# A change to a kernel

A Trainium2 kernel in raw Bass. Each change is traced through the code before it is run; then its result is given, and at the end why.

## The kernel

This version passes the check below. Parts that the changes do not touch are left out, as marked.

~~~python
from contextlib import ExitStack
import numpy as np
import concourse.bass as bass
from concourse import mybir
F32 = mybir.dt.float32
F32R = mybir.dt.float32r
BF16 = mybir.dt.bfloat16
I32 = mybir.dt.int32
ALU = mybir.AluOpType
ACT = mybir.ActivationFunctionType
AX = mybir.AxisListType
P = 128
BATCH, SEQ, H = 32, 64, 256
NH, HD = 16, 16
CC, CHD = 128, 8
INTER = 688
N_TOK = BATCH * SEQ
TILES = 2
GT = TILES * P
GROUPS = N_TOK // GT
HC = H // P
REST = P // 2
JWS = [min(P, INTER - REST - j0) for j0 in range(0, INTER - REST, P)] + [REST]
NJ = len(JWS)
J0 = np.cumsum([0] + JWS).tolist()
PAIRS = NH // 2
EPS = 1e-6
NEG = -1.0e30
RG = 32
C_ID, C_H16, C_H8, C_CAUS, C_BLK, C_ROPE, C_IOTA, C_NEXT, C_END = np.cumsum(
    [0, P, 2, 4, SEQ, P, 2 * HD, 1, 1]).tolist()
def shape_constants():
    c = np.zeros((P, C_END), np.float32)
    row = np.arange(P)
# ... lines 35 to 42 left out
    c[:SEQ, C_ROPE:C_ROPE + HD] = np.tile(np.cos(freq), (1, 2))
# ... lines 44 to 47 left out
def xattn_kernel(nc, d, out):
    ctx = ExitStack()
    with ctx:
        def sb(name, shape, dt=F32):
            return ctx.enter_context(nc.sbuf_tensor(name, shape, dt))
# ... lines 53 to 58 left out
        w_cq = sb("w_cq", [P, HC, CC])
        w_ckv = sb("w_ckv", [P, 2 * CC])
        w_cdense = sb("w_cdense", [P, H])
        w_mem = sb("w_mem", [P, HC, CC])
# ... lines 63 to 65 left out
        w_norm = sb("w_norm", [P, H])
        ln = sb("ln", [P, 3, HC])
# ... lines 68 to 73 stand in the diff
        route = sb("route", [P, N_TOK], BF16)
# ... lines 75 to 81 stand in the diff
        ctxT_a = sb("ctxT_a", [P, GT])
        ss = sb("ss", [P, 4, TILES])
# ... lines 84 to 90 stand in the diff
        pT = [kT[t][:, :].rearrange("p (a q) -> p a q", a=PAIRS) for t in range(TILES)]
        vb = [sb(f"vb{t}", [P, 2, PAIRS, 2, HD + 1]) for t in range(TILES)]
# ... lines 93 to 99 stand in the diff
        h1T = [qT[t][:, 2:4, :] for t in range(TILES)]
        cattT = [qT[t][:, 2, :] for t in range(TILES)]
# ... lines 102 to 106 left out
        hid = [sb(f"hid_{s}", [P, NJ, GT], F32R) for s in ("hi", "lo")]
        h3 = [sb(f"h3_{t}", [P, H]) for t in range(TILES)]
        h3m = [sb(f"h3m{t}", [P, 2 * H]) for t in range(TILES)]
        h3T = [h3m[t][:, 0:H].rearrange("p (c q) -> p c q", c=HC) for t in range(TILES)]
# ... lines 111 to 125 left out
        xyz = [ctx.enter_context(nc.psum_tensor(f"xyz{t}", [P, 3, 512], F32)) for t in range(TILES)]
        xy = [xyz[t][:, 0:2, :] for t in range(TILES)]
        yz = [xyz[t][:, 1:3, :].rearrange("p b (a w) -> p (b a) w", w=P) for t in range(TILES)]
        X = [xy[t][:, 0, :] for t in range(TILES)]
        Y = [xy[t][:, 1, :] for t in range(TILES)]
        Z = [xyz[t][:, 2, :] for t in range(TILES)]
        B = [ctx.enter_context(nc.psum_tensor(f"b_ps{t}", [P, 512], F32)) for t in range(TILES)]
        C = [B[1], B[0]]
        names = """ld_cst ld_pos ld_types ld_type0 type0_step last_ready route0_ready ld_ln ld_wa ld_wb ld_x ld_xT ld_ca ld_cb ld_bias ld_norm
# ... lines 135 to 143 stand in the diff
            zb_ready tz_ready gm_ready fused_ready ss4 r4v r4 out_ready""".split()
# ... lines 145 to 162 stand in the diff
            eng.tensor_scalar(ap, ap.bitcast(I32), 1.0, None, ALU.is_equal).then_inc(step, 1)
            eng.wait_ge(step, count)
            hot = ap.rearrange("p (b s) -> p b s", s=SEQ)
            eng.tensor_tensor(route[:, t0:t1].rearrange("p (b s) -> p b s", s=SEQ)[:, :, 0:SEQ - 1],
                              hot[:, :, 0:SEQ - 1], hot[:, :, 1:SEQ], ALU.mult).then_inc(done, 1)
        def half(n, t, b):
            return 4 * n + 2 * t + b + 1
        def first(n):
            return isinstance(n, int) and n == 0
# ... lines 172 to 180 left out
        for g, nm in enumerate(("gate", "up")):
            for e, k in enumerate("vl"):
                for c in range(HC):
                    cols = slice(g * INTER, (g + 1) * INTER)
# ... lines 185 to 193 left out
        def staged(k):
            _, _, hi, _, rows, cols = split[k]
            raw = stage[k % NSTAGE][0:rows, 0:cols]
            return raw if len(hi.shape) == 2 else raw.rearrange("p (j n) -> p j n", n=H)
        stored = [sem(f"stored{t}") for t in range(TILES)]
# ... lines 199 to 214 stand in the diff
            miT:0 mlp:0 hid:0 mlp:1 hid:1 mlp:2 mlp:3 hid:2 hid:3 mlp:4 hid:4 mlp:5 hid:5 down:0 down:1 h3T:0 h3T:1
            hw:0 hw:1 mscore:0 mscore:1 attnT:0 attnT:1 gate:0 gate:1"""
        STAGE_B = "miT mlp hid down h3T hw mscore attnT gate".split()
        def run(eng, steps):
            def one(order, a, b, more=True):
                for name, i in [s.split(":") for s in order.split()]:
                    ahead = name.startswith("next_")
                    name = name.removeprefix("next_")
                    if name in steps and (more or not ahead):
                        steps[name](b if name in STAGE_B else a + 1 if ahead else a, int(i))
            one(FIRST, 0, None)
            one(STEADY, 1, 0)
            with eng.Fori(2, GROUPS - 1) as n:
                one(STEADY, n, n - 1)
            one(STEADY, GROUPS - 1, GROUPS - 2, more=False)
            one(LAST, None, GROUPS - 1)
# ... lines 231 to 301 left out
        def _(act):
            def wsplit(n, k):
                _, norm, hi, _, _, _ = split[k]
                if k == 0:
                    act.wait_ge(S["ld_ln"], 16)
# ... lines 307 to 313 stand in the diff
                    act.wait_ge(S["v_ps"], 2 * n)
                act.activation(xs[1][0][:, :, :], xT[:, :, :], ACT.Copy).then_inc(S["xh_ready"], 1)
            def xsq(n, t):
                act.wait_ge(S["ld_x"], 16 * n + 16)
                if not first(n):
                    act.wait_ge(S["h2_ready"], tl(n, t) - 2)
                square_sum(x_sb[:, t, :], h1[t][:, :], 0, t, S["ssx"])
            def rope_v(n, t):
                act.wait_ge(S["v_ps"], tl(n, t))
                act.wait_ge(S["r1"], tl(n, t))
                v = Y[t][:, 0:H].rearrange("p (a e k) -> p a e k", e=2, k=HD)
                for b in range(2):
                    rows = slice(b * SEQ, (b + 1) * SEQ)
                    for e in range(2):
                        act.activation(vb[t][e * SEQ:(e + 1) * SEQ, b, :, e, 0:HD], v[rows, :, e, :], ACT.Copy,
# ... lines 329 to 335 stand in the diff
                    act.activation(E[t][:, b * 512:(b + 1) * 512], E[t][:, b * 512:(b + 1) * 512], ACT.Exp,
                                   scale=HD ** -0.5).then_inc(S["exp_ready"], 1)
            def probT(n, t):
                act.wait_ge(S["pT_psx"], tl(n, t))
                act.activation(pT[t][:, 0:4, :], X[t].rearrange("p (a q) -> p a q", a=4), ACT.Copy).then_inc(S["pT_readyx"], 1)
# ... lines 341 to 346 stand in the diff
            def h1T_(n, t):
# ... lines 348 to 371 stand in the diff
            def cctxT(n, t):
                act.wait_ge(S["cattT_ps"], tl(n, t))
                act.activation(cattT[t], Y[t][:, 0:CC], ACT.Copy).then_inc(S["cattT_ready"], 1)
            def cdense(n, t):
                act.wait_ge(S["h2_ready"], tl(n, t))
                square_sum(h2[t][:, :], att[t][:, :], 2, t, S["ss2"])
            def miT(n, t):
                act.wait_ge(S["miT_ps"], n + 1)
# ... lines 380 to 382 left out
            def mlp(n, j):
# ... lines 384 to 399 left out
            def hw(n, t):
# ... lines 401 to 405 left out
            def fold(n, t):
                act.wait_ge(S["fold_ps"], 1)
                act.activation(w_memT[:, H:2 * H], B[0][:, 0:H], ACT.Copy).then_inc(S["fold_ready"], 1)
            def mscore(n, t):
                act.wait_ge(S["mmax"], tl(n, t))
                act.activation(mw[t], C[t][:, 0:P], ACT.Exp, bias=mm[:, t, 0:1], accum_out=mm[:, t, 1:2]).then_inc(S["mexp"], 1)
                act.activation(mpg[t][:, :], C[t][:, H:2 * H], ACT.Copy).then_inc(S["mpg_ready"], 1)
            def attnT(n, t):
                act.wait_ge(S["mwT_ps"], tl(n, t))
                act.activation(mwT[t][:, :], C[t][:, P:2 * P], ACT.Copy).then_inc(S["mwT_ready"], 1)
            def gate(n, t):
                act.wait_ge(S["zb_ready"], tl(n, t))
                act.activation(z[t][:, :], z[t][:, :], ACT.Tanh, scale=0.5).then_inc(S["tz_ready"], 1)
# ... lines 419 to 425 stand in the diff
            def first_routes(n, t):
                dve.wait_ge(S["last_ready"], 1)
                dve.wait_ge(S["ld_type0"], 16)
                make_route(dve, 0, S["type0_step"], S["route0_ready"])
# ... lines 430 to 435 stand in the diff
                dve.tensor_copy(pos_f[0], pos_i).then_inc(S["pos_step"], 1)
                dve.wait_ge(S["pos_step"], 1)
                dve.tensor_scalar(pos_f[1], pos_f[0], 0.0, float(SEQ), ALU.is_lt, ALU.mult).then_inc(S["pos_step"], 1)
                dve.wait_ge(S["pos_step"], 2)
                dve.tensor_tensor(pos_f[2], pos_f[0], pos_f[1], ALU.add).then_inc(S["pos_step"], 1)
                dve.wait_ge(S["pos_step"], 3)
                dve.tensor_scalar(pos_f[0], pos_f[2], 0.0, float(SEQ - 1), ALU.max, ALU.min).then_inc(S["pos_step"], 1)
                dve.wait_ge(S["pos_step"], 4)
                dve.tensor_scalar(pos_f[1], pos_f[0], cst[0:SEQ, C_IOTA:C_IOTA + 1], None, ALU.is_equal).then_inc(S["hot_ready"], 1)
            def table(n, t):
# ... lines 446 to 448 left out
            def route_t_step(n, t):
                dve.wait_ge(S["ld_types_t"], 16)
                dve.tensor_scalar(hot_t[:, :, :], types_t[:, :, :], 1.0, None, ALU.is_equal).then_inc(S["route_t_step"], 1)
# ... lines 452 to 458 left out
            def wsplit(n, k):
# ... lines 460 to 476 left out
            def xsplit(n, t):
# ... lines 478 to 485 left out
            def xsq(n, t):
                dve.wait_ge(S["r1"], tl(n, t))
                dve.tensor_scalar(rope_r[:, t, :], rope[:, :], rstd[:, 0, t:t + 1], None, ALU.mult).then_inc(S["roper"], 1)
            def rope_q(n, t):
# ... lines 490 to 493 left out
                qk = X[t].rearrange("p (h d) -> p h d", d=HD)
                straight = E[t][:, 0:2 * H].rearrange("p (h d) -> p h d", d=HD)
                turned = E[t][:, 2 * H:4 * H].rearrange("p (h d) -> p h d", d=HD)
                hd2 = HD // 2
                def table(a, b):
                    return rope_r[:, t, a:b].unsqueeze(1).to_broadcast([P, 2 * NH, b - a])
                dve.tensor_tensor(straight, qk, table(0, HD), ALU.mult).then_inc(S["rope_a"], 1)
# ... lines 501 to 519 stand in the diff
                    heads = slice(b * PAIRS, (b + 1) * PAIRS)
                    dve.wait_ge(s_ps, half(n, t, b))
                    dve.tensor_reduce(mx[:, t, heads], s, AX.X, ALU.max).then_inc(max_ready, 1)
                    dve.wait_ge(max_ready, half(n, t, b))
                    dve.tensor_tensor(E[t][:, b * 512:(b + 1) * 512].rearrange("p (h k) -> p h k", k=SEQ), s,
                                      mx[:, t, heads].unsqueeze(2).to_broadcast([P, PAIRS, SEQ]), ALU.subtract).then_inc(sub_ready, 1)
            def score(n, t):
                max_sub(t, n, S["s_ps"], S["max_ready"], S["sub_ready"])
            def probT(n, t):
                dve.wait_ge(S["pT_psy"], tl(n, t))
                dve.tensor_copy(pT[t][:, 4:8, :], Y[t].rearrange("p (a q) -> p a q", a=4)).then_inc(S["pT_ready"], 1)
            def normed(n, t, hd, pv_ps, rec_ready, done):
                o = yz[t][:, :, 0:4 * (hd + 1)].rearrange("p a (b e d) -> p b a e d", b=2, e=2)
                dve.wait_ge(pv_ps, tl(n, t))
                for b in range(2):
                    rows = slice(b * SEQ, (b + 1) * SEQ)
                    dve.reciprocal(rec[rows, t, :].rearrange("p (a e) -> p a e", e=2), o[rows, b, :, :, hd]).then_inc(rec_ready, 1)
                for b in range(2):
                    rows = slice(b * SEQ, (b + 1) * SEQ)
# ... lines 539 to 542 left out
            def pv(n, t):
                normed(n, t, HD, S["pv_ps"], S["rec_ready"], S["att_ready"])
            def routed_add(out_, ps, rest, n, t, mid, done):
                dve.scalar_tensor_tensor(out=out_, in0=ps[:, 0:H], scalar=route_t[:, 0, bass.ds(2 * n + t, 1)], in1=rest,
                                         op0=ALU.mult, op1=ALU.add).then_inc(mid, 1)
                dve.wait_ge(mid, tl(n, t))
                dve.scalar_tensor_tensor(out=out_, in0=ps[:, H:2 * H], scalar=route_t[:, 1, bass.ds(2 * n + t, 1)], in1=out_,
                                         op0=ALU.mult, op1=ALU.add).then_inc(done, 1)
            def ctxT(n, t):
# ... lines 552 to 575 stand in the diff
                dve.wait_ge(S["cpT_psy"], tl(n, t))
                dve.tensor_copy(pT[t][:, 4:8, :], Y[t].rearrange("p (a q) -> p a q", a=4)).then_inc(S["cpT_ready"], 1)
            def cpv(n, t):
                normed(n, t, CHD, S["cpv_ps"], S["crec"], S["catt_ready"])
            def cdense(n, t):
                dve.wait_ge(S["cdense_ps"], tl(n, t))
                if not first(n):
                    dve.wait_ge(S["h3_ready"], tl(n, t) - 2)
                dve.tensor_tensor(h2[t][:, :], X[t][:, 0:H], h1[t][:, :], ALU.add).then_inc(S["h2_ready"], 1)
            def mi_(n, t):
                dve.wait_ge(S["r3"], tl(n, t))
                dve.tensor_scalar(mi[t][:, :], h2[t][:, :], rstd[:, 2, t:t + 1], None, ALU.mult).then_inc(S["mi_ready"], 1)
            def miT(n, t):
# ... lines 589 to 596 left out
            def mlp(n, j):
# ... lines 598 to 607 left out
            def down(n, t):
# ... lines 609 to 612 left out
            def mscore(n, t):
# ... lines 614 to 620 left out
            def gate(n, t):
# ... lines 622 to 628 left out
                dve.scalar_tensor_tensor(out=z[t][:, :], in0=z[t][:, :], scalar=1.0, in1=C[t][:, 0:H],
                                         op0=ALU.add, op1=ALU.mult).then_inc(S["gm_ready"], 1)
                dve.wait_ge(S["gm_ready"], tl(n, t))
                dve.wait_ge(S["mhalf"], tl(n, t))
                dve.scalar_tensor_tensor(out=h3[t][:, :], in0=z[t][:, :], scalar=mm[:, t, 3:4], in1=h3[t][:, :],
                                         op0=ALU.mult, op1=ALU.add).then_inc(S["fused_ready"], 1)
# ... lines 635 to 642 stand in the diff
            pool.dma_start(type_parts[0][0].bitcast(I32), d["types"][0, 0:GT].partition_broadcast(P)).then_inc(S["ld_type0"], 16)
            for k in range(2):
                pool.dma_start(pos_i[:, k * SEQ:(k + 1) * SEQ], d["pos"][0, :].partition_broadcast(SEQ)).then_inc(S["ld_pos"], 16)
# ... lines 646 to 669 stand in the diff
                pool.tensor_tensor(s[0][1][:, :, :], s[1][1][:, :, :].bitcast(F32), m, ALU.mult).then_inc(v_ready, 1)
            def routes(n, k):
                pool.wait_ge(S["ld_types"], 16 * (len(type_parts) - 1))
                make_route(pool, k, S["type_step"], S["route_ready"])
            def xsplit(n, t):
                if first(n):
# ... lines 676 to 680 left out
            def xsq(n, t):
                if not first(n):
                    pool.wait_ge(S["vb_ready"], 4 * (tl(n, t) - 2))
                inv_rms(0, t, n, S["ssx"], S["r1v"], S["r1"])
# ... lines 685 to 700 stand in the diff
                inv_rms(2, t, n, S["ss2"], S["r3v"], S["r3"])
            def miT(n, t):
                route_v_lo(n, ms, S["ml_ready"], S["mv_lo"])
            def hid_lo(n, j):
                pool.wait_ge(S["hid_hi"], NJ * n + j + 1)
                pool.tensor_tensor(hid[1][0:JWS[j], j, :], th[j % 2][0:JWS[j], :], hid[0][0:JWS[j], j, :].bitcast(F32),
                                   ALU.subtract).then_inc(S["hid_lo"], 1)
            def hw(n, t):
                if first(n):
                    pool.wait_ge(S["ld_bias"], 16)
                pool.wait_ge(S["g1_ready"], tl(n, t))
# ... lines 712 to 718 stand in the diff
                (sh, sl), (mh, ml) = stationary, moving
                pe.matmul(o, sh, mh, start=start, stop=False)
                pe.matmul(o, sh, ml, start=False, stop=False)
                return pe.matmul(o, sl, mh, start=False, stop=stop)
            def table(n, t):
                pe.wait_ge(S["ld_cst"], 16)
                pe.wait_ge(S["hot_ready"], 1)
                pe.matmul(Z[0][:, 0:2 * HD], pos_f[1], cst[0:SEQ, C_ROPE:C_ROPE + 2 * HD], start=True, stop=True).then_inc(S["rope_ps"], 1)
            def qkv(n, t):
                cols = slice(t * P, (t + 1) * P)
# ... lines 729 to 735 stand in the diff
                    for e in range(2):
                        if e == 1:
                            pe.wait_ge(S["xs_hi"], n + 1)
                        for c in range(HC):
                            for s in range(2):
                                pe.matmul(o, xs[e][0][:, c, cols], w_qkv[s][:, e, c, a:b], start=(e == 0 and c == 0 and s == 0), stop=False)
                    pe.wait_ge(S["xs_lo"], n + 1)
                    for e in range(2):
# ... lines 744 to 783 stand in the diff
                        pe.wait_ge(exp_ready, half(n, t, a // 4))
                    last = pe.transpose(xy[t][:, a // 4, (a % 4) * P:(a % 4 + 1) * P], E[t][:, a * P:(a + 1) * P], ident)
                    if a == 3:
                        last.then_inc(psx, 1)
                last.then_inc(psy, 1)
            def probT(n, t):
# ... lines 790 to 796 stand in the diff
                pe.wait_ge(S["pT_readyx"], tl(n, t))
                pe.wait_ge(S["pT_ready"], tl(n, t))
                apply(t, HD, S["pv_ps"])
            def ctxT(n, t):
                pe.wait_ge(S["att_ready"], half(n, t, 1))
# ... lines 802 to 807 stand in the diff
                    pe.wait_ge(S["wsplit_lo"], N_DENSE)
                for c in range(HC):
                    last = split_product(X[t], [attT[t][s][:, c, :] for s in range(2)],
                                         [w_dense[s][:, c, :, :].rearrange("p e n -> p (e n)") for s in range(2)],
                                         start=(c == 0), stop=(c == HC - 1))
# ... lines 813 to 841 stand in the diff
                pe.wait_ge(S["cpT_readyx"], tl(n, t))
                pe.wait_ge(S["cpT_ready"], tl(n, t))
                apply(t, CHD, S["cpv_ps"])
            def cctxT(n, t):
                pe.wait_ge(S["catt_ready"], half(n, t, 1))
                pe.transpose(Y[t][:, 0:CC], att[t][:, 0:CC], ident).then_inc(S["cattT_ps"], 1)
            def cdense(n, t):
                pe.wait_ge(S["cattT_ready"], tl(n, t))
                pe.matmul(X[t][:, 0:H], cattT[t], w_cdense[:, :], start=True, stop=True).then_inc(S["cdense_ps"], 1)
            def miT(n, t):
                for t in range(TILES):
                    pe.wait_ge(S["mi_ready"], tl(n, t))
                    for c in range(HC):
                        last = pe.transpose(Z[1][:, c * GT + t * P:c * GT + (t + 1) * P], mi[t][:, c * P:(c + 1) * P], ident)
                last.then_inc(S["miT_ps"], 1)
            def mlp(n, j):
# ... lines 858 to 890 left out
            def h3T_(n, t):
                pe.wait_ge(S["h3_ready"], tl(n, t))
                for c in range(HC):
                    last = pe.transpose(C[t][:, c * P:(c + 1) * P], h3[t][:, c * P:(c + 1) * P], ident)
                pe.wait_ge(S["ld_cb"], 16 * n + 16)
                pe.matmul(C[t][:, H:2 * H], ctxT_b[:, t * P:(t + 1) * P], w_memT[:, 0:H], start=True, stop=True).then_inc(S["h3T_ps"], 1)
            def hw(n, t):
# ... lines 898 to 900 left out
                for c in range(HC):
                    last = pe.matmul(C[t][:, H:2 * H], h3T[t][:, c, :], w_gate[:, c, :], start=(c == 0), stop=(c == HC - 1))
                last.then_inc(S["hw_ps"], 1)
            def fold(n, t):
                pe.wait_ge(S["ld_wb"], 16 * 4)
                for c in range(HC):
                    last = pe.matmul(B[0][:, 0:H], w_mem[:, c, :], w_gate2[:, c, :], start=(c == 0), stop=(c == HC - 1))
                last.then_inc(S["fold_ps"], 1)
                pe.wait_ge(S["fold_ready"], 1)
            def mscore(n, t):
# ... lines 911 to 915 left out
            def attnT(n, t):
                pe.wait_ge(S["mexp"], tl(n, t))
                pe.wait_ge(S["mpg_ready"], tl(n, t))
                pe.transpose(C[t][:, P:2 * P], mw[t], ident).then_inc(S["mwT_ps"], 1)
            def gate(n, t):
# ... lines 921 to 928 stand in the diff
    from concourse.bass_utils import run_bass_kernel_spmd
# ... lines 930 to 953 left out
~~~

## The check

Each version is built for the chip and then run in the instruction-level simulator with its race detector on. The run must end, and the outputs must be finite and agree with the reference within bounds. A version can fail by a data race, a semaphore race, a deadlock, NaN or inf, wrong values, a read of memory that it has not written, or a refusal by the build. The simulator fills memory that was never written with NaN and refuses most reads of bytes that still belong to an earlier tile.

## Change 1, to the kernel above

~~~diff
--- before.py
+++ after.py
@@ -68,6 +68,7 @@
         cst = sb("cst", [P, C_END])
         ident = cst[:, C_ID:C_ID + P]
         ident_h = sb("ident_h", [P, P], BF16)
+        ident_q = sb("ident_q", [P, 2, SEQ], BF16)
         causal_h = sb("causal_h", [P, 8, SEQ], BF16)
         block_h = sb("block_h", [P, P], BF16)
         rope = sb("rope", [P, 2 * HD])
@@ -75,7 +76,7 @@
         types_t = sb("types_t", [P, 2, TILES * GROUPS], I32)
         hot_t = sb("hot_t", [P, 2, TILES * GROUPS])
         route_t = sb("route_t", [P, 2, TILES * GROUPS])
-        pow_eps = sb("pow_eps", [P, 2])
+        pow_eps = sb("pow_eps", [P, 3])
         x_sb = sb("x_sb", [P, TILES, H])
         xT = sb("xT", [P, HC, GT])
         xs = [[sb(f"xs_{e}{s}", [P, HC, GT], F32R) for s in ("hi", "lo")] for e in "vl"]
@@ -84,7 +85,7 @@
         var = sb("var", [P, 4, TILES])
         rstd = sb("rstd", [P, 4, TILES])
         rope_r = sb("rope_r", [P, TILES, 2 * HD])
-        qkz = [sb(f"qkz{t}", [P, 8, P]) for t in range(TILES)]
+        qk = [sb(f"qk{t}", [P, 2 * H]) for t in range(TILES)]
         qT = [sb(f"qT{t}", [P, 4, P]) for t in range(TILES)]
         kT = [sb(f"kT{t}", [P, 16 * SEQ]) for t in range(TILES)]
         E = [sb(f"E{t}", [P, NH * SEQ]) for t in range(TILES)]
@@ -93,7 +94,6 @@
         mx = sb("mx", [P, TILES, NH])
         rec = sb("rec", [P, TILES, NH])
         att = [sb(f"att{t}", [P, H]) for t in range(TILES)]
-        kc = att
         attT = [[sb(f"attT{t}_{s}", [P, HC, P], F32R) for s in ("hi", "lo")] for t in range(TILES)]
         h1 = [sb(f"h1_{t}", [P, H]) for t in range(TILES)]
         mi = att
@@ -135,9 +135,9 @@
             wsplit_hi wsplit_lo cst_ready pos_step hot_ready rope_ps rope_ready zeroed type_step route_ready ld_types_t
             route_t_step route_t_ready small_ready cq_ready
             xh_ready xl_ready xv_hi xv_lo xs_hi xs_lo ssx r1v r1 roper
-            qk_ps v_ps rope_a rope_b qkz_a_ready qkz_b_ready vb_ready q_ps k_ps qT_ready kc_ready kTa_ready kT_ready s_ps max_ready sub_ready exp_ready
+            qk_ps v_ps rope_a rope_b qr_ready kr_ready vb_ready q_ps k_ps qT_ready kTa_ready kT_ready sa_ps s_ps max_ready sub_ready exp_ready
             pT_psx pT_psy pT_readyx pT_ready pv_ps rec_ready att_ready attT_ps attT_hi attT_lo dense_ps h1a h1_ready ss1 r2v r2
-            h1T_ps h1T_ready cq_ps ckv_ps cq_ev ck_ev cvb_ready cQ_ps cK_ps cqT_ready ckc_ready ckTa_ready ckT_ready cs_ps cmax csub cexp
+            h1T_ps h1T_ready cq_ps ckv_ps cvb_ready cqT_ready ckT_ready csa_ps cs_ps cmax csub cexp
             cpT_psx cpT_psy cpT_readyx cpT_ready cpv_ps crec catt_ready cattT_ps cattT_ready cdense_ps h2_ready ss2 r3v r3 mi_ready
             miT_ps mh_ready ml_ready mv_hi mv_lo ms_hi ms_lo gu_ps th_ready up_ready gt_ready hid_ready hid_hi hid_lo down_ps h3a h3_ready h3T_ps h3T_ready
             hw_ps hw_ready g1_ready g1b_ready mpg_ready fold_ps fold_ready ms_ps mmax mexp mrec mhalf mwT_ps mwT_ready gate_ps
@@ -145,18 +145,15 @@
         S = {n: sem(n) for n in names}
         def tl(n, t):
             return 2 * n + t + 1
-        def add_turned(eng, t, b, done):
-            rows = slice(b * SEQ, (b + 1) * SEQ)
-            eng.tensor_tensor(qkz[t][rows, :, b * SEQ:(b + 1) * SEQ],
-                              E[t][rows, 0:2 * H].rearrange("p (g c) -> p g c", g=8),
-                              E[t][rows, 2 * H:4 * H].rearrange("p (g c) -> p g c", g=8), ALU.add).then_inc(done, 1)
-        def expand(eng, t, groups, g0, g1, done):
-            heads = NH // groups // 2
+        def add_turned(eng, t, part, done):
+            cols = slice(part * H, (part + 1) * H)
+            eng.tensor_tensor(qk[t][:, cols], E[t][:, cols], E[t][:, 2 * H + part * H:2 * H + (part + 1) * H], ALU.add).then_inc(done, 1)
+        def expand(eng, t, kT_ps, heads, g0, g1, done):
             mask = cst[:, C_H16:C_H16 + 2] if heads == 2 else cst[:, C_H8:C_H8 + 4]
             shape = [P, g1 - g0, heads, SEQ]
-            eng.tensor_tensor(kT[t][:, g0 * heads * SEQ:g1 * heads * SEQ].rearrange("p (g h k) -> p g h k", g=g1 - g0, h=heads),
-                              kc[t][:, g0 * SEQ:g1 * SEQ].rearrange("p (g k) -> p g k", g=g1 - g0).unsqueeze(2).to_broadcast(shape),
-                              mask.unsqueeze(1).unsqueeze(3).to_broadcast(shape), ALU.mult).then_inc(done, 1)
+            return eng.tensor_tensor(kT[t][:, g0 * heads * SEQ:g1 * heads * SEQ].rearrange("p (g h k) -> p g h k", g=g1 - g0, h=heads),
+                                     kT_ps[:, g0 * SEQ:g1 * SEQ].rearrange("p (g k) -> p g k", g=g1 - g0).unsqueeze(2).to_broadcast(shape),
+                                     mask.unsqueeze(1).unsqueeze(3).to_broadcast(shape), ALU.mult).then_inc(done, 1)
         def make_route(eng, k, step, done):
             ap, t0, t1 = type_parts[k]
             count = max(k, 1)
@@ -199,16 +196,16 @@
         wload = [sem(f"wload{k}") for k in range(NSTAGE)]
         FIRST = """
             first_routes:0 wsplit:0 xsplit:0 pos:0 table:0 wsplit:1 wsplit:2 wsplit:3 wsplit:4 route_t:0 wsplit:5
-            xsq:0 qkv:0 xsq:1 rope:0 routes:1 qkT:0 wsplit:6 qkv:1 rope:1 score:0 qkT:1 wsplit:7 wsplit:8 wsplit:9
-            wsplit:10 routes:2 probT:0 score:1 pv:0 ctxT:0 probT:1 wsplit:11 wsplit:12 routes:3 wsplit:13 dense:0
-            pv:1 h1T:0 routes:4 wsplit:14 ctxT:1 cproj:0 wsplit:15 cqkT:0 wsplit:16 wsplit:17 routes:5 routes:6
-            cscore:0 dense:1 fold:0 h1T:1 cproj:1 cprobT:0 cqkT:1 wsplit:18 cscore:1 cpv:0 cprobT:1 wsplit:19
+            xsq:0 qkv:0 xsq:1 rope:0 routes:1 qkT:0 wsplit:6 qkv:1 rope:1 score_a:0 qkT:1 score:0 wsplit:7 wsplit:8 wsplit:9
+            wsplit:10 routes:2 probT:0 score_a:1 pv:0 score:1 ctxT:0 probT:1 wsplit:11 wsplit:12 routes:3 wsplit:13 dense:0
+            pv:1 h1T:0 routes:4 wsplit:14 ctxT:1 cproj:0 wsplit:15 wsplit:16 wsplit:17 routes:5 routes:6
+            cscore_a:0 dense:1 cscore:0 fold:0 h1T:1 cproj:1 cprobT:0 wsplit:18 cscore_a:1 cpv:0 cscore:1 cprobT:1 wsplit:19
             cctxT:0 next_xsplit:0 cdense:0 cpv:1 wsplit:20 next_qkv:0 mi:0 next_xsq:0 cctxT:1 next_rope:0 cdense:1
             next_xsq:1 next_qkv:1 wsplit:21 mi:1 next_rope:1"""
         STEADY = """
-            miT:0 qkT:0 qkT:1 mlp:0 score:0 mlp:1 probT:0 hid:0 hid:1 mlp:2 pv:0 hid:2 mlp:3 hid:3 score:1 ctxT:0
-            mlp:4 probT:1 dense:0 pv:1 hid:4 h1T:0 next_xsplit:0 mlp:5 cproj:0 hid:5 ctxT:1 down:0 cqkT:0 dense:1
-            h3T:0 cscore:0 h1T:1 down:1 cprobT:0 cproj:1 hw:0 cqkT:1 h3T:1 mscore:0 cscore:1 cpv:0 hw:1 cprobT:1
+            miT:0 qkT:0 qkT:1 mlp:0 score_a:0 mlp:1 score:0 probT:0 hid:0 hid:1 mlp:2 pv:0 hid:2 mlp:3 hid:3 score_a:1 ctxT:0 score:1
+            mlp:4 probT:1 dense:0 pv:1 hid:4 h1T:0 next_xsplit:0 mlp:5 cproj:0 hid:5 ctxT:1 down:0 dense:1
+            h3T:0 cscore_a:0 h1T:1 cscore:0 down:1 cprobT:0 cproj:1 hw:0 h3T:1 mscore:0 cscore_a:1 cpv:0 cscore:1 hw:1 cprobT:1
             attnT:0 cctxT:0 mscore:1 cdense:0 gate:0 cpv:1 next_xsq:0 mi:0 next_qkv:0 cctxT:1 attnT:1 next_rope:0
             cdense:1 gate:1 mi:1 next_xsq:1 next_qkv:1 next_rope:1"""
         LAST = """
@@ -307,7 +304,7 @@
                 act.wait_ge(wload[k % NSTAGE], 16 * (k // NSTAGE + 1))
                 act.activation(hi, staged(k), ACT.Copy, scale=ln[:, norm[0], norm[1]:norm[1] + 1] if norm else 1.0).then_inc(S["wsplit_hi"], 1)
             def square_sum(src, scratch, k, t, done):
-                act.activation(scratch, src, ACT.Square, scale=H ** -0.5, accum_out=ss[:, k, t:t + 1]).then_inc(done, 1)
+                act.activation(scratch, src, ACT.Square, scale=((CHD if k == 1 else 1) / H) ** 0.5, accum_out=ss[:, k, t:t + 1]).then_inc(done, 1)
             def xsplit(n, t):
                 act.wait_ge(S["ld_xT"], 16 * n + 16)
                 if not first(n):
@@ -329,7 +326,7 @@
                                        scale=rstd[rows, 0, t:t + 1]).then_inc(S["vb_ready"], 1)
             def qkT(n, t):
                 act.wait_ge(S["q_ps"], tl(n, t))
-                act.activation(qT[t][:, :, :], Z[t][:, :].rearrange("p (g q) -> p g q", g=4), ACT.Copy).then_inc(S["qT_ready"], 1)
+                act.activation(qT[t][:, 0:2, :], Y[t][:, 0:H].rearrange("p (c q) -> p c q", c=HC), ACT.Copy).then_inc(S["qT_ready"], 1)
             def score(n, t):
                 for b in range(2):
                     act.wait_ge(S["sub_ready"], half(n, t, b))
@@ -341,6 +338,12 @@
             def ctxT(n, t):
                 act.wait_ge(S["attT_ps"], tl(n, t))
                 act.activation(attT[t][0][:, :, :], Y[t][:, 0:H].rearrange("p (c q) -> p c q", c=HC), ACT.Copy).then_inc(S["attT_hi"], 1)
+                act.wait_ge(S["ckT_ready"], tl(n, t))
+                v = Z[t][:, P:P + CC].rearrange("p (a e k) -> p a e k", e=2, k=CHD)
+                for b in range(2):
+                    rows = slice(b * SEQ, (b + 1) * SEQ)
+                    for e in range(2):
+                        act.activation(vb[t][e * SEQ:(e + 1) * SEQ, b, :, e, HD - CHD:HD], v[rows, :, e, :], ACT.Copy).then_inc(S["cvb_ready"], 1)
             def dense(n, t):
                 act.wait_ge(S["h1_ready"], tl(n, t))
                 square_sum(h1[t][:, :], att[t][:, :], 1, t, S["ss1"])
@@ -348,24 +351,14 @@
                 act.wait_ge(S["h1T_ps"], tl(n, t))
                 act.activation(h1T[t][:, :, :], Z[t][:, 0:H].rearrange("p (c q) -> p c q", c=HC), ACT.Copy).then_inc(S["h1T_ready"], 1)
             def cproj(n, t):
-                act.wait_ge(S["ckv_ps"], tl(n, t))
-                for b in range(2):
-                    rows = slice(b * SEQ, (b + 1) * SEQ)
-                    act.activation(qkz[t][rows, 2:4, b * SEQ:(b + 1) * SEQ],
-                                   X[t][rows, 0:CC].rearrange("p (g c) -> p g c", g=2), ACT.Copy).then_inc(S["ck_ev"], 1)
-                v = X[t][:, CC:2 * CC].rearrange("p (a e k) -> p a e k", e=2, k=CHD)
-                for b in range(2):
-                    rows = slice(b * SEQ, (b + 1) * SEQ)
-                    for e in range(2):
-                        act.activation(vb[t][e * SEQ:(e + 1) * SEQ, b, :, e, HD - CHD:HD], v[rows, :, e, :], ACT.Copy).then_inc(S["cvb_ready"], 1)
-            def cqkT(n, t):
-                act.wait_ge(S["cQ_ps"], tl(n, t))
-                act.activation(qT[t][:, 0:2, :], Z[t][:, 0:2 * P].rearrange("p (g q) -> p g q", g=2), ACT.Copy).then_inc(S["cqT_ready"], 1)
+                act.wait_ge(S["cq_ps"], tl(n, t))
+                act.activation(qT[t][:, 0, :], Y[t][:, 0:CC], ACT.Copy).then_inc(S["cqT_ready"], 1)
             def cscore(n, t):
+                act.wait_ge(S["r2"], tl(n, t))
                 for b in range(2):
                     act.wait_ge(S["csub"], half(n, t, b))
                     act.activation(E[t][:, b * 512:(b + 1) * 512], E[t][:, b * 512:(b + 1) * 512], ACT.Exp,
-                                   scale=CHD ** -0.5).then_inc(S["cexp"], 1)
+                                   scale=rstd[:, 1, t:t + 1]).then_inc(S["cexp"], 1)
             def cprobT(n, t):
                 act.wait_ge(S["cpT_psx"], tl(n, t))
                 act.activation(pT[t][:, 0:4, :], X[t].rearrange("p (a q) -> p a q", a=4), ACT.Copy).then_inc(S["cpT_readyx"], 1)
@@ -419,7 +412,7 @@
                 act.wait_ge(S["fused_ready"], tl(n, t))
                 square_sum(h3[t][:, :], z[t][:, :], 3, t, S["ss4"])
             run(act, dict(wsplit=wsplit, xsplit=xsplit, rope=rope_v, qkT=qkT, score=score, probT=probT, ctxT=ctxT, dense=dense, h1T=h1T_,
-                          cproj=cproj, cqkT=cqkT, cscore=cscore, cprobT=cprobT, cctxT=cctxT, cdense=cdense, miT=miT, mlp=mlp,
+                          cproj=cproj, cscore=cscore, cprobT=cprobT, cctxT=cctxT, cdense=cdense, miT=miT, mlp=mlp,
                           hid=hid_hi, h3T=h3T_, hw=hw, fold=fold, mscore=mscore, attnT=attnT, gate=gate, xsq=xsq))
         @block.vector
         def _(dve):
@@ -430,6 +423,8 @@
             def pos_step(n, t):
                 dve.wait_ge(S["ld_cst"], 16)
                 dve.tensor_copy(ident_h[:, :], ident).then_inc(S["cst_ready"], 1)
+                dve.tensor_tensor(ident_q[:, :, :], ident[:, 0:SEQ].unsqueeze(1).to_broadcast([P, 2, SEQ]),
+                                  ident[:, SEQ:P].unsqueeze(1).to_broadcast([P, 2, SEQ]), ALU.add).then_inc(S["cst_ready"], 1)
                 dve.tensor_copy(causal_h[:, :, :], cst[:, C_CAUS:C_CAUS + SEQ].unsqueeze(1).to_broadcast([P, 8, SEQ])).then_inc(S["cst_ready"], 1)
                 dve.tensor_copy(block_h[:, :], cst[:, C_BLK:C_BLK + P]).then_inc(S["cst_ready"], 1)
                 dve.wait_ge(S["ld_pos"], 32)
@@ -501,19 +496,14 @@
                 dve.tensor_tensor(turned[:, :, 0:hd2], qk[:, :, hd2:HD], table(HD, HD + hd2), ALU.mult).then_inc(S["rope_b"], 1)
                 dve.tensor_tensor(turned[:, :, hd2:HD], qk[:, :, 0:hd2], table(HD + hd2, 2 * HD), ALU.mult).then_inc(S["rope_b"], 1)
                 dve.wait_ge(S["rope_b"], 4 * n + 2 * t + 2)
-                add_turned(dve, t, 1, S["qkz_b_ready"])
-            def compact(t, groups, done):
-                dve.tensor_reduce(kc[t][:, 0:groups * SEQ].rearrange("p (g k) -> p g k", g=groups),
-                                  Y[t][:, 0:groups * P].rearrange("p (g b k) -> p g k b", g=groups, b=2), AX.X, ALU.add).then_inc(done, 1)
+                dve.wait_ge(S["rope_a"], tl(n, t))
+                add_turned(dve, t, 1, S["kr_ready"])
             def qkT(n, t):
                 dve.wait_ge(S["k_ps"], tl(n, t))
                 if not first(n):
-                    dve.wait_ge(S["miT_ps"], n)
-                compact(t, 4, S["kc_ready"])
-                dve.wait_ge(S["kc_ready"], tl(n, t))
-                if not first(n):
                     dve.wait_ge(S["cpv_ps"], tl(n, t) - 2)
-                expand(dve, t, 4, 0, 2, S["kTa_ready"])
+                expand(dve, t, Z[t], 2, 0, 2, S["kTa_ready"])
+                expand(dve, t, Z[t], 2, 2, 4, S["kT_ready"])
             def max_sub(t, n, s_ps, max_ready, sub_ready):
                 for b in range(2):
                     s = xy[t][:, b, :].rearrange("p (h k) -> p h k", k=SEQ)
@@ -552,24 +542,13 @@
                 dve.wait_ge(S["attT_hi"], tl(n, t))
                 dve.tensor_tensor(attT[t][1][:, :, :], Y[t][:, 0:H].rearrange("p (c q) -> p c q", c=HC),
                                   attT[t][0][:, :, :].bitcast(F32), ALU.subtract).then_inc(S["attT_lo"], 1)
+                dve.wait_ge(S["ckv_ps"], tl(n, t))
+                expand(dve, t, Z[t], 4, 0, 2, S["ckT_ready"])
             def dense(n, t):
                 dve.wait_ge(S["dense_ps"], tl(n, t))
                 if not first(n):
                     dve.wait_ge(S["h2_ready"], tl(n, t) - 2)
                 routed_add(h1[t][:, :], X[t], x_sb[:, t, :], n, t, S["h1a"], S["h1_ready"])
-            def cproj(n, t):
-                dve.wait_ge(S["cq_ps"], tl(n, t))
-                dve.wait_ge(S["r2"], tl(n, t))
-                for b in range(2):
-                    rows = slice(b * SEQ, (b + 1) * SEQ)
-                    dve.tensor_scalar(qkz[t][rows, 0:2, b * SEQ:(b + 1) * SEQ],
-                                      Y[t][rows, 0:CC].rearrange("p (g c) -> p g c", g=2),
-                                      rstd[rows, 1, t:t + 1], None, ALU.mult).then_inc(S["cq_ev"], 1)
-            def cqkT(n, t):
-                dve.wait_ge(S["cK_ps"], tl(n, t))
-                compact(t, 2, S["ckc_ready"])
-                dve.wait_ge(S["ckc_ready"], tl(n, t))
-                expand(dve, t, 2, 0, 1, S["ckTa_ready"])
             def cscore(n, t):
                 max_sub(t, n, S["cs_ps"], S["cmax"], S["csub"])
             def cprobT(n, t):
@@ -635,8 +614,8 @@
                 dve.wait_ge(S["r4"], tl(n, t))
                 dve.scalar_tensor_tensor(out=z[t][:, :], in0=h3[t][:, :], scalar=rstd[:, 3, t:t + 1], in1=w_norm[:, :],
                                          op0=ALU.mult, op1=ALU.mult).then_inc(S["out_ready"], 1)
-            run(dve, dict(first_routes=first_routes, pos=pos_step, table=table, route_t=route_t_step, wsplit=wsplit, xsplit=xsplit, rope=rope_q, qkT=qkT, score=score, probT=probT, pv=pv, ctxT=ctxT, dense=dense, cproj=cproj,
-                          cqkT=cqkT, cscore=cscore, cprobT=cprobT, cpv=cpv, cdense=cdense, mi=mi_, miT=miT, mlp=mlp, down=down,
+            run(dve, dict(first_routes=first_routes, pos=pos_step, table=table, route_t=route_t_step, wsplit=wsplit, xsplit=xsplit, rope=rope_q, qkT=qkT, score=score, probT=probT, pv=pv, ctxT=ctxT, dense=dense,
+                          cscore=cscore, cprobT=cprobT, cpv=cpv, cdense=cdense, mi=mi_, miT=miT, mlp=mlp, down=down,
                           mscore=mscore, attnT=attnT, gate=gate, xsq=xsq))
         @block.gpsimd
         def _(pool):
@@ -646,24 +625,24 @@
             pool.memset(route[:, SEQ - 1:N_TOK:SEQ], 0.0).then_inc(S["last_ready"], 1)
             pool.memset(pow_eps[:, 0:1], -0.5).then_inc(S["small_ready"], 1)
             pool.memset(pow_eps[:, 1:2], EPS).then_inc(S["small_ready"], 1)
-            pool.wait_ge(S["small_ready"], 2)
+            pool.memset(pow_eps[:, 2:3], CHD * EPS).then_inc(S["small_ready"], 1)
+            pool.wait_ge(S["small_ready"], 3)
             for t in range(TILES):
-                pool.memset(qkz[t][:, :, :], 0.0).then_inc(S["zeroed"], 1)
                 pool.memset(vb[t][:, :, :, :, :], 0.0).then_inc(S["zeroed"], 1)
-            pool.wait_ge(S["zeroed"], 2 * TILES)
+            pool.wait_ge(S["zeroed"], TILES)
             for t in range(TILES):
                 for e in range(2):
                     rows = slice(e * SEQ, (e + 1) * SEQ)
                     pool.memset(vb[t][rows, :, :, e, HD:HD + 1], 1.0).then_inc(S["zeroed"], 1)
-                    pool.wait_ge(S["zeroed"], 2 * TILES + 2 * t + e + 1)
+                    pool.wait_ge(S["zeroed"], TILES + 2 * t + e + 1)
             def inv_rms(k, t, n, sums, mid, done):
                 pool.wait_ge(sums, tl(n, t))
-                pool.tensor_tensor(var[:, k, t:t + 1], ss[:, k, t:t + 1], pow_eps[:, 1:2], ALU.add).then_inc(mid, 1)
+                pool.tensor_tensor(var[:, k, t:t + 1], ss[:, k, t:t + 1], pow_eps[:, 2:3] if k == 1 else pow_eps[:, 1:2], ALU.add).then_inc(mid, 1)
                 pool.wait_ge(mid, tl(n, t))
                 pool.tensor_tensor(rstd[:, k, t:t + 1], var[:, k, t:t + 1], pow_eps[:, 0:1], ALU.pow).then_inc(done, 1)
             def route_v_lo(n, s, lo_ready, v_ready):
                 m = route[:, bass.ds(n * GT, GT)].unsqueeze(1).to_broadcast([P, HC, GT])
-                pool.wait_ge(S["zeroed"], 4 * TILES)
+                pool.wait_ge(S["zeroed"], 3 * TILES)
                 if isinstance(n, int) and n == 1:
                     pool.wait_ge(S["route_ready"], len(type_parts) - 1)
                 pool.wait_ge(lo_ready, n + 1)
@@ -685,16 +664,8 @@
             def rope_add(n, t):
                 pool.wait_ge(S["rope_a"], tl(n, t))
                 pool.wait_ge(S["rope_b"], 4 * n + 2 * t + 2)
-                add_turned(pool, t, 0, S["qkz_a_ready"])
-                pool.wait_ge(S["qkz_a_ready"], tl(n, t))
-            def qkT(n, t):
-                pool.wait_ge(S["kc_ready"], tl(n, t))
-                if not first(n):
-                    pool.wait_ge(S["cpv_ps"], tl(n, t) - 2)
-                expand(pool, t, 4, 2, 4, S["kT_ready"])
-            def cqkT(n, t):
-                pool.wait_ge(S["ckc_ready"], tl(n, t))
-                expand(pool, t, 2, 1, 2, S["ckT_ready"])
+                add_turned(pool, t, 0, S["qr_ready"])
+                pool.wait_ge(S["qr_ready"], tl(n, t))
             def dense(n, t):
                 inv_rms(1, t, n, S["ss1"], S["r2v"], S["r2"])
             def cdense(n, t):
@@ -712,7 +683,7 @@
                 pool.tensor_tensor(z[t][:, :], z[t][:, :], b_gate[:, :], ALU.add).then_inc(S["g1b_ready"], 1)
             def gate(n, t):
                 inv_rms(3, t, n, S["ss4"], S["r4v"], S["r4"])
-            run(pool, dict(routes=routes, xsplit=xsplit, xsq=xsq, rope=rope_add, qkT=qkT, cqkT=cqkT, dense=dense, cdense=cdense, miT=miT, hid=hid_lo, hw=hw, gate=gate))
+            run(pool, dict(routes=routes, xsplit=xsplit, xsq=xsq, rope=rope_add, dense=dense, cdense=cdense, miT=miT, hid=hid_lo, hw=hw, gate=gate))
         @block.tensor
         def _(pe):
             def split_product(o, stationary, moving, start, stop):
@@ -729,7 +700,7 @@
                 pe.wait_ge(S["xv_hi"], n + 1)
                 if first(n):
                     pe.wait_ge(S["wsplit_lo"], 4)
-                    pe.wait_ge(S["zeroed"], 4 * TILES)
+                    pe.wait_ge(S["zeroed"], 3 * TILES)
                 else:
                     pe.wait_ge(S["h2_ready"], tl(n, t) - 2)
                 for o, a, b, done in ((X[t], 0, 2 * H, S["qk_ps"]), (Y[t][:, 0:H], 2 * H, 3 * H, S["v_ps"])):
@@ -744,40 +715,42 @@
                         for c in range(HC):
                             last = pe.matmul(o, xs[e][1][:, c, cols], w_qkv[0][:, e, c, a:b], start=False, stop=(e == 1 and c == HC - 1))
                     last.then_inc(done, 1)
-            def turn(n, t, groups, q_ps, k_ps):
-                for g in range(groups):
-                    last = pe.transpose(Z[t][:, g * P:(g + 1) * P], qkz[t][:, g, :], ident)
-                last.then_inc(q_ps, 1)
-                for g in range(groups):
-                    last = pe.transpose(Y[t][:, g * P:(g + 1) * P], qkz[t][:, groups + g, :], ident)
-                last.then_inc(k_ps, 1)
             def qkT(n, t):
-                pe.wait_ge(S["qkz_a_ready"], tl(n, t))
-                pe.wait_ge(S["qkz_b_ready"], tl(n, t))
-                pe.wait_ge(S["vb_ready"], 4 * tl(n, t))
+                pe.wait_ge(S["kr_ready"], tl(n, t))
                 if t == 1 and not first(n):
                     pe.wait_ge(S["ml_ready"], n)
-                turn(n, t, 4, S["q_ps"], S["k_ps"])
-            def strip_scores(t, g, groups, masked, done):
-                w = 2 * SEQ * 4 // groups
-                for b in range(2):
+                for c in range(HC):
+                    last = pe.transpose(Z[t][:, c * P:(c + 1) * P], qk[t][:, H + c * P:H + (c + 1) * P], ident)
+                last.then_inc(S["k_ps"], 1)
+                pe.wait_ge(S["qr_ready"], tl(n, t))
+                pe.wait_ge(S["vb_ready"], 4 * tl(n, t))
+                for c in range(HC):
+                    last = pe.transpose(Y[t][:, c * P:(c + 1) * P], qk[t][:, c * P:(c + 1) * P], ident)
+                last.then_inc(S["q_ps"], 1)
+            def strip_scores(t, turn, c, chunks, masked, done):
+                w = 2 * SEQ * 2 // chunks
+                for strip in range(4):
+                    b, hp = (strip + turn) % 2, strip // 2
                     q = slice(b * SEQ, (b + 1) * SEQ)
-                    for hp in range(2):
-                        rows = slice(b * SEQ + hp * RG, b * SEQ + (hp + 1) * RG)
-                        last = pe.matmul(xy[t][q, hp, g * w:(g + 1) * w], qT[t][rows, g, q], kT[t][rows, g * w:(g + 1) * w],
-                                         start=not masked, stop=True, skip_group_check=True)
-                        if g == groups - 1 and b == 1:
-                            last.then_inc(done, 1)
+                    rows = slice(strip * RG, (strip + 1) * RG)
+                    o = (2 * c + strip % 2) * w
+                    last = pe.matmul(xy[t][q, hp, o:o + w], qT[t][rows, c, q], kT[t][rows, (2 * c + b) * w:(2 * c + b + 1) * w],
+                                     start=not masked, stop=True, skip_group_check=True)
+                    if c == chunks - 1 and (strip == 3 or strip == 1 and turn == 1):
+                        last.then_inc(done, 1)
+            def score_a(n, t):
+                pe.wait_ge(S["qT_ready"], tl(n, t))
+                for hp in range(2):
+                    rows = slice(hp * SEQ, (hp + 1) * SEQ)
+                    pe.matmul(xy[t][:, hp, :], ident_q[rows, :, :].rearrange("p a q -> p (a q)"),
+                              causal_h[rows, :, :].rearrange("p h k -> p (h k)"), start=True, stop=True, skip_group_check=True)
+                for c in range(HC):
+                    pe.wait_ge(S[("kTa_ready", "kT_ready")[c]], tl(n, t))
+                    strip_scores(t, 0, c, HC, True, S["sa_ps"])
             def score(n, t):
-                pe.wait_ge(S["qT_ready"], tl(n, t))
-                pe.wait_ge(S["kTa_ready"], tl(n, t))
-                for hp in range(2):
-                    pe.matmul(xy[t][:, hp, :], ident_h[:, :], causal_h[:, :, :].rearrange("p h k -> p (h k)"), start=True, stop=True,
-                              skip_group_check=True)
-                for g in range(4):
-                    if g == 2:
-                        pe.wait_ge(S["kT_ready"], tl(n, t))
-                    strip_scores(t, g, 4, True, S["s_ps"])
+                pe.wait_ge(S["sa_ps"], tl(n, t))
+                for c in range(HC):
+                    strip_scores(t, 1, c, HC, True, S["s_ps"])
             def turn_probs(n, t, exp_ready, psx, psy):
                 for a in range(PAIRS):
                     if a % 4 == 0:
@@ -790,7 +763,7 @@
                 turn_probs(n, t, S["exp_ready"], S["pT_psx"], S["pT_psy"])
             def apply(t, hd, done):
                 for k in range(PAIRS):
-                    a = 2 * (k % 4) + k // 4 if hd == HD else 4 * (k % 4 // 2) + 2 * (k // 4) + k % 2
+                    a = 4 * (k % 4 // 2) + 2 * (k // 4) + k % 2 if hd == HD else k
                     last = pe.matmul(yz[t][:, a, 0:4 * (hd + 1)], pT[t][:, k, :], vb[t][:, :, a, :, HD - hd:HD + 1], start=True, stop=True)
                 last.then_inc(done, 1)
             def pv(n, t):
@@ -802,6 +775,12 @@
                 for c in range(HC):
                     last = pe.transpose(Y[t][:, c * P:(c + 1) * P], att[t][:, c * P:(c + 1) * P], ident)
                 last.then_inc(S["attT_ps"], 1)
+                pe.wait_ge(S["ld_ca"], 16 * n + 16)
+                if first(n):
+                    pe.wait_ge(S["ld_wa"], 16 * (HC + 2))
+                tok = slice(t * P, (t + 1) * P)
+                pe.matmul(Z[t][:, 0:P], w_ckv[:, 0:CC], ctxT_a[:, tok], start=True, stop=True)
+                pe.matmul(Z[t][:, P:P + CC], ctxT_a[:, tok], w_ckv[:, CC:2 * CC], start=True, stop=True).then_inc(S["ckv_ps"], 1)
             def dense(n, t):
                 pe.wait_ge(S["attT_lo"], tl(n, t))
                 if first(n):
@@ -813,29 +792,23 @@
                 last.then_inc(S["dense_ps"], 1)
             def h1T_(n, t):
                 pe.wait_ge(S["h1_ready"], tl(n, t))
+                pe.wait_ge(S["cvb_ready"], 4 * tl(n, t))
                 for c in range(HC):
                     last = pe.transpose(Z[t][:, c * P:(c + 1) * P], h1[t][:, c * P:(c + 1) * P], ident)
                 last.then_inc(S["h1T_ps"], 1)
             def cproj(n, t):
-                pe.wait_ge(S["ld_ca"], 16 * n + 16)
                 pe.wait_ge(S["h1T_ready"], tl(n, t))
                 if first(n):
-                    pe.wait_ge(S["ld_wa"], 16 * (HC + 2))
                     pe.wait_ge(S["cq_ready"], HC)
-                pe.matmul(X[t][:, 0:2 * CC], ctxT_a[:, t * P:(t + 1) * P], w_ckv[:, :], start=True, stop=True).then_inc(S["ckv_ps"], 1)
-                for c in range(HC):
-                    last = pe.matmul(Y[t][:, 0:CC], h1T[t][:, c, :], w_cq[:, c, :], start=(c == 0), stop=(c == HC - 1))
+                for c in range(HC):
+                    last = pe.matmul(Y[t][:, 0:P], w_cq[:, c, :], h1T[t][:, c, :], start=(c == 0), stop=(c == HC - 1))
                 last.then_inc(S["cq_ps"], 1)
-            def cqkT(n, t):
-                pe.wait_ge(S["cq_ev"], 2 * tl(n, t))
-                pe.wait_ge(S["ck_ev"], 2 * tl(n, t))
-                turn(n, t, 2, S["cQ_ps"], S["cK_ps"])
+            def cscore_a(n, t):
+                pe.wait_ge(S["cqT_ready"], tl(n, t))
+                strip_scores(t, 0, 0, 1, False, S["csa_ps"])
             def cscore(n, t):
-                pe.wait_ge(S["cqT_ready"], tl(n, t))
-                pe.wait_ge(S["cvb_ready"], 4 * tl(n, t))
-                for g in range(2):
-                    pe.wait_ge(S[("ckTa_ready", "ckT_ready")[g]], tl(n, t))
-                    strip_scores(t, g, 2, False, S["cs_ps"])
+                pe.wait_ge(S["csa_ps"], tl(n, t))
+                strip_scores(t, 1, 0, 1, False, S["cs_ps"])
             def cprobT(n, t):
                 turn_probs(n, t, S["cexp"], S["cpT_psx"], S["cpT_psy"])
             def cpv(n, t):
@@ -921,8 +894,8 @@
                 pe.wait_ge(S["mwT_ready"], tl(n, t))
                 pe.matmul(C[t][:, 0:H], mwT[t][:, :], mp[t], start=True, stop=True)
                 pe.matmul(C[t][:, H:2 * H], mwT[t][:, :], mpg[t][:, :], start=True, stop=True).then_inc(S["gate_ps"], 1)
-            run(pe, dict(table=table, qkv=qkv, qkT=qkT, score=score, probT=probT, pv=pv, ctxT=ctxT, dense=dense, h1T=h1T_, cproj=cproj,
-                         cqkT=cqkT, cscore=cscore, cprobT=cprobT, cpv=cpv, cctxT=cctxT, cdense=cdense, miT=miT, mlp=mlp,
+            run(pe, dict(table=table, qkv=qkv, qkT=qkT, score_a=score_a, score=score, probT=probT, pv=pv, ctxT=ctxT, dense=dense, h1T=h1T_, cproj=cproj,
+                         cscore_a=cscore_a, cscore=cscore, cprobT=cprobT, cpv=cpv, cctxT=cctxT, cdense=cdense, miT=miT, mlp=mlp,
                          down=down, h3T=h3T_, hw=hw, fold=fold, mscore=mscore, attnT=attnT, gate=gate))
 def kernel(**inputs):
     import concourse.bacc as bacc
~~~

### Trace

1. Hunks in order.
 - `ident_q` [P,2,64] bf16 is new, and `pow_eps` grows to 3 columns.
 - `qkz` (4 KiB per tile) becomes `qk` (2 KiB), and the alias `kc = att` goes.
 - Semaphores: `qr_ready kr_ready sa_ps csa_ps` come in; `qkz_*`, `kc_ready`, `cq_ev`, `ck_ev`, `cQ_ps`, `cK_ps`, `ckc_ready`, `ckTa_ready` go.
 - `add_turned` writes `qk`; `expand` reads PSUM.
 - `FIRST` and `STEADY` gain `score_a`, `cscore_a` and lose `cqkT`.
 - ACT: `square_sum` scale, `qkT`, `ctxT` (cross V), `cproj`, `cscore` scale.
 - DVE: `ident_q`, rope, `qkT`, `ctxT`; `cproj` and `cqkT` go.
 - Pool: memsets, `zeroed` counts, `inv_rms`; `qkT` and `cqkT` go.
 - PE: `qkT`, `strip_scores`, `score_a`/`score`, `apply`, `ctxT`, `h1T_`, `cproj`, `cscore_a`/`cscore`.

2. `ident_q` sums identity columns 0:64 and 64:128, doubled: entry (r,a,q) is 1 where r%64 = q. With rows hp*64 to hp*64+63, output partition a*64+q gets `causal_h[hp*64+q]`. The old product put `causal_h[p]` on partition p, and both batches need the same mask, so the two agree. Does PE see `ident_q` written? DVE writes it before `hot_ready`, which PE awaits in `table`; the Trainium skill's PSUM page gives VectorE a strict FIFO queue. `cst_ready` now gets 4 increments; no printed line waits for it. All four come from one engine.

3. Rope. `straight` fills E 0:512, `turned` 512:1024. Part 0 adds E[0:256] to E[512:768], part 1 E[256:512] to E[768:1024]; widths match `qk`. The local `qk = X[t].rearrange` in `rope_q` could hide the list, but `add_turned` is defined outside and resolves the outer name. DVE awaits `rope_b` and `rope_a`; Pool does too. The next write to E is `max_sub`, behind `s_ps`, behind `qT_ready`, `q_ps`, `qr_ready`: ordered.

4. PE `qkT`. K goes to Z[t][:,0:256] after `kr_ready`; Q goes to Y after `qr_ready` and `vb_ready`. Can Z still be in use without the `vb_ready` wait? On trip 0, Z[0] held the rope table, read by DVE before its rope. Later, Z held `cpv` output; PE awaited `catt_ready` in `cctxT`. Z[1] held `miT`, closed by `ml_ready >= n`. DVE reads Z while PE writes Y, a different bank.

5. `expand` for self: group g=2c+b is 64 columns of Z, spread to kT[g*128:(g+1)*128], calls 0:2 and 2:4 filling 512 columns. The second input is the SBUF mask, so just one tensor input is PSUM. kT aliases pT, and `cpv_ps >= tl-2` guards the rewrite. The removed `miT_ps` wait protected `att` from `compact`; `att` is next written by `normed` after `pv_ps(n)`, which PE raises after `miT`.

6. `strip_scores`, chunks=2, w=128. Turn 0: strips 0,1 write bank 0 on partitions 0-63 and 64-127; strips 2,3 write bank 1 likewise. Turn 1 swaps batches. Could two row tiles meet in one bank × quadrant? Within a turn each bank × quadrant has one strip. Between turns PE waits `sa_ps`, raised on strip 3 of c=1; the TensorE page says matmuls complete in program order. The mask matmul for bank hp uses rows hp*64 to hp*64+63, the row groups of strips 2hp and 2hp+1, so it shares rows with every strip that follows into that bank.

7. Counts. Turn 0 raises `sa_ps` once per tile: tl is 1,2,3. Turn 1 raises `s_ps` at strips 1 and 3 of the last c: 2 per tile, matching `half` 1,2 then 3,4. At strip 1, bank 0 has had its last write; DVE reads bank 0 while PE writes bank 1.

8. Head order. Head 8c+2*strip+j lands in bank strip//2, column (2c+strip%2)*128+j*64, so block k=4hp+2c+s holds pair 4c+2hp+s. `apply` gives a=4*(k%4//2)+2*(k//4)+k%2, the same. Cross: w=256, head 4*strip+j sits at block 2*strip+j//2, and `a = k` fits. The kT group is b, columns b*256. Accumulation: self has start=False onto written mask bits; cross has start=True with one matmul per region, clearing bits but not data.

9. Cross K,V move to `ctxT`. PE has awaited `att_ready`, so DVE has finished reading pv in Z. Z 0:128 gets K features by token, Z 128:256 V by token. DVE expands after `ckv_ps` into kT 0:512, which is pT; PE `pv` precedes that increment. ACT copies V only after `ckT_ready`, so the two never read the bank together. vb was read by `pv` earlier. `h1T_` awaits `cvb_ready >= 4*tl` before overwriting Z: four ACT copies per tile.

10. `cproj` writes Y after DVE's `attT_lo` read, awaited in `dense`. qT plane 0 is apart from h1T planes 2:4. `cscore_a` writes X and Y: X's reader is closed by `h1_ready`, Y's by `cqT_ready`. kT reaches PE through `cvb_ready`, itself after `ckT_ready`.

11. Scale. ss[1] is now 8*mean, eps 8*EPS, so rstd[1] carries 8**-0.5 times the norm. It is applied per token partition in the Exp; being positive, it commutes with the max subtraction. ACT awaits `r2`. No printed line still uses rstd[1] as the plain norm.

12. Pool counts: `zeroed` goes 2, then 3 to 6; waits are 2, 2+2t+e+1 (max 6) and 3*TILES=6. `small_ready` reaches 3. Nothing printed expects 8.

13. Deadlock. `FIRST`: PE runs score_a:0, qkT:1, score:0; DVE runs qkT:1 then score:0; score_a:0 needs only qkT:0 results. Around ctxT:0, PE waits `ld_wa`, DVE `ckv_ps`, ACT `ckT_ready`, all before wsplit:11. If `ld_wa` were issued behind stage loads needing wsplit 11 or later, this would hang; the DMA lines are omitted. `STEADY`: cscore_a:0, h1T:1, cscore:0 needs dense:1 and ctxT:1, both earlier on DVE and ACT.

14. No fault follows from the printed lines. The riskiest access is turn 1 writing a bank × quadrant another row strip wrote in turn 0, closed by `pe.wait_ge(S["sa_ps"], tl(n, t))`. The earlier `ld_wa` wait remains the main unknown. The forecast is a pass.

Verdict before the run: it passes the check (chance of passing: 77 in 100).

### Result

The version passed the check.

## Why change 1 passed

A near version failed with a data race:

~~~text
PsumBankConflict: PSUM bank conflict (core 0): PE WRITE(xyz0) and the earlier PE WRITE(xyz0) both use PSUM bank 0, partitions 64-95, and nothing orders them: the earlier instruction is PE instruction #57 and engine PE is only synchronized with PE instructions through #29. PSUM collision: two Tensor Engine matmuls from different row tiles (stationary operands at SBUF partitions 32 and 0, tiling mode 32x64) write the same PSUM bank quadrant (partitions 64-127 and 64-127) without ordering. The PE array runs different row tiles of one tiling mode concurrently; on trn2 this is NRT error 1004 (PSUM_COLLISION) at 4 or more fp32 columns per matmul and silently wrong sums at 1-2 columns.
[cut]
~~~

From that version to this one (the hunks that bear on the fault; 2 others are left out):

~~~diff
--- before.py
+++ after.py
@@ -197,14 +197,14 @@
         FIRST = """
             first_routes:0 wsplit:0 xsplit:0 pos:0 table:0 wsplit:1 wsplit:2 wsplit:3 wsplit:4 route_t:0 wsplit:5
-            xsq:0 qkv:0 xsq:1 rope:0 routes:1 qkT:0 wsplit:6 qkv:1 rope:1 score:0 qkT:1 wsplit:7 wsplit:8 wsplit:9
-            wsplit:10 routes:2 probT:0 score:1 pv:0 ctxT:0 probT:1 wsplit:11 wsplit:12 routes:3 wsplit:13 dense:0
+            xsq:0 qkv:0 xsq:1 rope:0 routes:1 qkT:0 wsplit:6 qkv:1 rope:1 score_a:0 qkT:1 score:0 wsplit:7 wsplit:8 wsplit:9
+            wsplit:10 routes:2 probT:0 score_a:1 pv:0 score:1 ctxT:0 probT:1 wsplit:11 wsplit:12 routes:3 wsplit:13 dense:0
             pv:1 h1T:0 routes:4 wsplit:14 ctxT:1 cproj:0 wsplit:15 wsplit:16 wsplit:17 routes:5 routes:6
-            cscore:0 dense:1 fold:0 h1T:1 cproj:1 cprobT:0 wsplit:18 cscore:1 cpv:0 cprobT:1 wsplit:19
+            cscore_a:0 dense:1 cscore:0 fold:0 h1T:1 cproj:1 cprobT:0 wsplit:18 cscore_a:1 cpv:0 cscore:1 cprobT:1 wsplit:19
             cctxT:0 next_xsplit:0 cdense:0 cpv:1 wsplit:20 next_qkv:0 mi:0 next_xsq:0 cctxT:1 next_rope:0 cdense:1
             next_xsq:1 next_qkv:1 wsplit:21 mi:1 next_rope:1"""
         STEADY = """
-            miT:0 qkT:0 qkT:1 mlp:0 score:0 mlp:1 probT:0 hid:0 hid:1 mlp:2 pv:0 hid:2 mlp:3 hid:3 score:1 ctxT:0
+            miT:0 qkT:0 qkT:1 mlp:0 score_a:0 mlp:1 score:0 probT:0 hid:0 hid:1 mlp:2 pv:0 hid:2 mlp:3 hid:3 score_a:1 ctxT:0 score:1
             mlp:4 probT:1 dense:0 pv:1 hid:4 h1T:0 next_xsplit:0 mlp:5 cproj:0 hid:5 ctxT:1 down:0 dense:1
-            h3T:0 cscore:0 h1T:1 down:1 cprobT:0 cproj:1 hw:0 h3T:1 mscore:0 cscore:1 cpv:0 hw:1 cprobT:1
+            h3T:0 cscore_a:0 h1T:1 cscore:0 down:1 cprobT:0 cproj:1 hw:0 h3T:1 mscore:0 cscore_a:1 cpv:0 cscore:1 hw:1 cprobT:1
             attnT:0 cctxT:0 mscore:1 cdense:0 gate:0 cpv:1 next_xsq:0 mi:0 next_qkv:0 cctxT:1 attnT:1 next_rope:0
             cdense:1 gate:1 mi:1 next_xsq:1 next_qkv:1 next_rope:1"""
@@ -728,17 +728,16 @@
                     last = pe.transpose(Y[t][:, c * P:(c + 1) * P], qk[t][:, c * P:(c + 1) * P], ident)
                 last.then_inc(S["q_ps"], 1)
-            def strip_scores(t, c, chunks, masked, done):
+            def strip_scores(t, turn, c, chunks, masked, done):
                 w = 2 * SEQ * 2 // chunks
-                for turn in range(2):
-                    for strip in range(4):
-                        b, hp = (strip + turn) % 2, strip // 2
-                        q = slice(b * SEQ, (b + 1) * SEQ)
-                        rows = slice(strip * RG, (strip + 1) * RG)
-                        o = (chunks * (strip % 2) if chunks == 1 else 2 * c + strip % 2) * w
-                        last = pe.matmul(xy[t][q, hp, o:o + w], qT[t][rows, c, q], kT[t][rows, (2 * c + b) * w:(2 * c + b + 1) * w],
-                                         start=not masked, stop=True, skip_group_check=True)
-                        if c == chunks - 1 and turn == 1 and strip % 2 == 1:
-                            last.then_inc(done, 1)
-            def score(n, t):
+                for strip in range(4):
+                    b, hp = (strip + turn) % 2, strip // 2
+                    q = slice(b * SEQ, (b + 1) * SEQ)
+                    rows = slice(strip * RG, (strip + 1) * RG)
+                    o = (2 * c + strip % 2) * w
+                    last = pe.matmul(xy[t][q, hp, o:o + w], qT[t][rows, c, q], kT[t][rows, (2 * c + b) * w:(2 * c + b + 1) * w],
+                                     start=not masked, stop=True, skip_group_check=True)
+                    if c == chunks - 1 and (strip == 3 or strip == 1 and turn == 1):
+                        last.then_inc(done, 1)
+            def score_a(n, t):
                 pe.wait_ge(S["qT_ready"], tl(n, t))
                 for hp in range(2):
@@ -748,5 +747,9 @@
                 for c in range(HC):
                     pe.wait_ge(S[("kTa_ready", "kT_ready")[c]], tl(n, t))
-                    strip_scores(t, c, HC, True, S["s_ps"])
+                    strip_scores(t, 0, c, HC, True, S["sa_ps"])
+            def score(n, t):
+                pe.wait_ge(S["sa_ps"], tl(n, t))
+                for c in range(HC):
+                    strip_scores(t, 1, c, HC, True, S["s_ps"])
             def turn_probs(n, t, exp_ready, psx, psy):
                 for a in range(PAIRS):
@@ -801,7 +804,10 @@
                     last = pe.matmul(Y[t][:, 0:P], w_cq[:, c, :], h1T[t][:, c, :], start=(c == 0), stop=(c == HC - 1))
                 last.then_inc(S["cq_ps"], 1)
+            def cscore_a(n, t):
+                pe.wait_ge(S["cqT_ready"], tl(n, t))
+                strip_scores(t, 0, 0, 1, False, S["csa_ps"])
             def cscore(n, t):
-                pe.wait_ge(S["cqT_ready"], tl(n, t))
-                strip_scores(t, 0, 1, False, S["cs_ps"])
+                pe.wait_ge(S["csa_ps"], tl(n, t))
+                strip_scores(t, 1, 0, 1, False, S["cs_ps"])
             def cprobT(n, t):
                 turn_probs(n, t, S["cexp"], S["cpT_psx"], S["cpT_psy"])
~~~

The riskiest spot is `strip_scores`. In turn 0, strip 1 (stationary rows from 32) writes `xy[t]` bank 0, partitions 64-127; in turn 1, strip 0 (rows from 0) writes the same bank and partitions. Program order on PE does not separate two row tiles of one tiling mode.

What separates them is `pe.wait_ge(S["sa_ps"], tl(n, t))` at the head of `score`. `sa_ps` is raised on strip 3 of the last chunk of turn 0, and since matmuls complete in program order (the Trainium skill's TensorE page), every turn-0 write has landed by then. `cscore` does the same with `csa_ps`. Inside one turn each bank and quadrant belongs to a single strip, over both values of `c`.

The near version looped `for turn in range(2)` inside one call with no wait between turns. Its message names exactly these operands: stationary partitions 32 and 0, mode 32x64, bank 0 of `xyz0`, both writing 64-127. The pair is likely strips 1 and 0 of opposite turns in `score`; the message does not name the step.

The deciding rule, that different row tiles of one tiling mode may not write one PSUM bank quadrant unordered, comes from the message; the PSUM page supports it.

The trace in hindsight. The forecast was right. Step 6 decided it: it asked whether two row tiles meet in one bank and quadrant, and closed it with the `sa_ps` wait; step 7 recounted the increments (one `sa_ps`, two `s_ps` per tile). Step 14 named the same access. `csa_ps` was not traced by name, but has the same form.



Steps 2 and 13 leaned on left-out lines: the equal halves of the causal mask and the absence of `cst_ready` readers in step 2, the `ld_wa` loads in step 13. The pass settles all three for this check, in the simulator only; a run on the chip is not run.

To carry over. When a matmul loop is re-tiled to small row tiles, list for each PSUM bank and quadrant which stationary start partitions write it, and wherever two different row tiles of one tiling mode follow each other there, require a semaphore wait on the completion of the first tile's last matmul there, or of a later matmul, or an explicit drain on PE between them.
